# A change to a kernel

A Trainium2 kernel in raw Bass. Each change is traced through the code before it is run; then its result is given, and at the end why.

## The inputs

The reference program's inputs, by name, type and shape:

~~~text
x: float32 [16, 64, 128, 128]
L0_conv_bias: float32 [1, 64, 1, 1]
L0_conv_up_filter: float32 [12, 12]
L0_conv_dn_filter: float32 [12, 12]
L1_conv_ln1_w: float32 [1, 64, 1, 1]
L1_conv_ln1_b: float32 [1, 64, 1, 1]
L1_conv_pw1_w: float32 [128, 64]
L1_conv_pw1_b: float32 [128]
L1_conv_dw_w: float32 [128, 1, 3, 3]
L1_conv_dw_b: float32 [128]
L1_conv_sca_w: float32 [64, 64]
L1_conv_sca_b: float32 [64]
L1_conv_pw2_w: float32 [64, 64]
L1_conv_pw2_b: float32 [64]
L1_conv_ln2_w: float32 [1, 64, 1, 1]
L1_conv_ln2_b: float32 [1, 64, 1, 1]
L1_conv_pw3_w: float32 [128, 64]
L1_conv_pw3_b: float32 [128]
L1_conv_pw4_w: float32 [64, 64]
L1_conv_pw4_b: float32 [64]
L1_conv_beta1: float32 [1, 64, 1, 1]
L1_conv_beta2: float32 [1, 64, 1, 1]
~~~

## The kernel

This version passes the check below. Parts that the changes do not touch are left out, as marked.

~~~python
from contextlib import ExitStack
import concourse.bass as bass
from concourse import mybir
F32 = mybir.dt.float32
F32R = mybir.dt.float32r
BF16 = mybir.dt.bfloat16
I32 = mybir.dt.int32
ALU = mybir.AluOpType
ACT = mybir.ActivationFunctionType
AX = mybir.AxisListType
P = 128
UP = 2 * P
TAPS = 12
PAD_LO = (TAPS - 1) // 2
PAIRS = TAPS + 1
CENTRE = TAPS // 2 - 1
SLOPE = 0.2
GAIN = float(2.0 ** 0.5)
RANK1_TOL = 2.0 ** -21
LN_EPS = 1e-6
def build(nc, x, bias, up_filter, dn_filter, ln1_w, ln1_b, pw1_w, pw1_b, dw_w, dw_b, sca_w, sca_b,
          pw2_w, pw2_b, ln2_w, ln2_b, pw3_w, pw3_b, pw4_w, pw4_b, beta1, beta2, out):
    B, C, H, W = x.shape
    assert (C, H, W) == (64, P, P) and tuple(up_filter.shape) == (TAPS, TAPS)
    IMGS = B * C
    STEPS = IMGS // 2
    HW = H * W
    HALF = HW // 2
    CHUNK_ROWS = 16
    CHUNKS = H // CHUNK_ROWS
    BLOCK_ROWS = 4
    BLOCKS = CHUNK_ROWS // BLOCK_ROWS
    N = BLOCK_ROWS * W
    TAIL = HALF // N
    l0_out = nc.dram_tensor("l0_out", [IMGS, H, W], F32, kind="Internal").ap()
# ... lines 36 to 39 left out
    with ExitStack() as ctx:
        def sb(name, shape, dt=F32):
            return ctx.enter_context(nc.sbuf_tensor(name, shape, dt))
        def sem(name):
            return ctx.enter_context(nc.semaphore(name))
        bank = [ctx.enter_context(nc.psum_tensor(f"bank{i}", [P, 512], F32)) for i in range(8)]
# ... lines 46 to 48 left out
        def prep_only(pattern, **dims):
            n = 1
            for d in dims.values():
                n *= d
            taken[0] += n
            assert taken[0] <= stage_home.shape[-1]
            return stage_home[:, taken[0] - n:taken[0]].rearrange(pattern, **dims)
# ... lines 56 to 63 left out
        BAND = 2 * UP
        tap_of = sb("tap_of", [P, BAND], I32)
        res = sb("res", [P, HALF])
        gate = sb("gate", [P, HALF])
        split = sb("split", [P, 2, CHUNK_ROWS + 2, W + 2], F32R)
        paired = sb("paired", [P, 2, CHUNK_ROWS + 2, W + 2], F32R)
        masked = gate[:, 0:PAIRS * BAND].rearrange("p (t o) -> p t o", t=PAIRS)
        t_out = sb("t_out", [P, 2, 2, N])
        part = sb("part", [P, 4, 2, N], F32R)
        col_pair = sb("col_pair", [P, 2, CHUNK_ROWS, W], F32R)
        band = t_out[:, :, :, :].rearrange("p a b n -> p (a b n)")[:, 0:2 * BAND].rearrange(
            "p (a o) -> p a o", a=2)
        band_hi, band_lo = (part[:, s, :, :].rearrange("p h n -> p (h n)").rearrange("p (a o) -> p a o", a=2)
                            for s in range(2))
        used = {}
        def work(home, pattern, **dims):
            n = 1
            for d in dims.values():
                n *= d
            at = used.get(id(home), 0)
            used[id(home)] = at + n
            assert at + n <= home.shape[-1]
            return home[:, at:at + n].rearrange(pattern, **dims)
# ... lines 87 to 101 left out
        PADW = W + 6
# ... lines 103 to 111 left out
        w_hi = sb("w_hi", [P, 9, P], F32R)
        w_lo_pair = sb("w_lo_pair", [P, 3, P], F32R)
        w_lo_col = sb("w_lo_col", [P, P], F32R)
        w_lo_last = sb("w_lo_last", [P, P], F32R)
# ... lines 116 to 118 left out
        ident = prep_only("p (a b) -> p (a b)", a=1, b=P)
        swap = sb("swap", [P, P])
        diag_of = sb("diag_of", [P, P], I32)
        part_of = sb("part_of", [P, P], I32)
        w_nat = prep_only("p (n a c) -> p n a c", n=5, a=2, c=C)
        dwc = sb("dwc", [P, 9])
        colsum = sb("colsum", [P, 8])
        corr_o = prep_only("p (a b) -> p (a b)", a=1, b=P)
        corr = sb("corr", [P, P])
        corr_part = sb("corr_part", [P, P], BF16)
        edge_cols = sb("edge_cols", [P, BLOCK_ROWS, 2], BF16)
        edge_top = sb("edge_top", [P, W], BF16)
        edge_bottom = sb("edge_bottom", [P, W], BF16)
        wbd2 = sb("wbd2", [P, P])
        wbd2_b = sb("wbd2_b", [P, P])
        wbd3 = sb("wbd3", [P, 2, P])
        wbd3_b = sb("wbd3_b", [P, 2, P])
        wbd4 = sb("wbd4", [P, P])
        wsca = sb("wsca", [P, P])
# ... lines 138 to 142 left out
        col_o = sb("col_o", [P, 4])
# ... lines 144 to 148 left out
        ln2ab = sb("ln2ab", [P, 2])
        bias3 = sb("bias3", [P, 2])
        gsum = sb("gsum", [P, CHUNKS * BLOCKS // 2])
        gtot = sb("gtot", [P, 1])
        attn = sb("attn", [P, 1])
        filt_landed = sem("filt_landed")
        const_landed = sem("const_landed")
        tap_index = sem("tap_index")
        dve_prep = sem("dve_prep")
        taps_ready = sem("taps_ready")
        corr_ready = sem("corr_ready")
        consts_ready = sem("consts_ready")
        bias_spread = sem("bias_spread")
        bands_ready = sem("bands_ready")
        x_landed = [sem(f"x_landed{i}") for i in range(2)]
        x_biased = sem("x_biased")
        x_hi_ready = sem("x_hi_ready")
        x_split = sem("x_split")
        s1_done = sem("s1_done")
# ... lines 168 to 182 left out
        g_zeroed = sem("g_zeroed")
        g_biased = sem("g_biased")
        g_up_done = sem("g_up_done")
        g_scaled = sem("g_scaled")
        g_z_ready = sem("g_z_ready")
        g_down_done = sem("g_down_done")
        g_y_ready = sem("g_y_ready")
        g_stored = [sem(f"g_stored{i}") for i in range(2)]
        pe_prep = sem("pe_prep")
        w1_ready = sem("w1_ready")
        res_landed = [sem(f"res_landed{i}") for i in range(4)]
        stage_landed = [sem(f"stage_landed{i}") for i in range(2)]
        pads_zeroed = sem("pads_zeroed")
        pair_top = sem("pair_top")
        pair_bottom = sem("pair_bottom")
        col_lower = sem("col_lower")
        col_upper = sem("col_upper")
        first_landed = sem("first_landed")
        chunk_landed = [sem(f"chunk_landed{i}") for i in range(2)]
# ... lines 202 to 232 left out
        u2_done = sem("u2_done")
        u1_done = sem("u1_done")
        tgate2_ready = sem("tgate2_ready")
        gate2_ready = sem("gate2_ready")
        pw4_done = sem("pw4_done")
        sum_ready = sem("sum_ready")
        outb_ready = sem("outb_ready")
        out_stored = [sem(f"out_stored{i}") for i in range(2)]
        block = ctx.enter_context(nc.Block())
        def each_step(eng, step, lags):
            def live(g):
                return [0 <= g - lag < STEPS for lag in range(lags)]
            for g in range(8):
                step(g, g // 2, g % 4, live(g))
            with eng.Fori(2, STEPS // 4) as i:
                for k in range(4):
                    step(i * 4 + k, i * 2 + k // 2, k, [True] * lags)
            for g in range(STEPS, STEPS + lags - 1):
                step(g, g // 2, g % 4, live(g))
        UNITS = IMGS // 4
        def each_unit(eng, unit, lag):
            for u in range(4):
                unit(u, u % 2, True, u >= 1)
            with eng.Fori(2, UNITS // 2) as i:
                for k in range(2):
                    unit(i * 2 + k, k, True, True)
            if lag:
                unit(UNITS, 0, False, True)
        def by_rank(eng, separable, general):
            eng.wait_ge(rank_known, 1)
            flag = eng.value_load(is_rank1[0:1, 0:1], min_val=0, max_val=1)
            with eng.If(flag > 0):
                separable()
            with eng.Else():
                general()
        def each_batch(eng, batch):
            batch(0, True, False, B > 1)
            if B > 2:
                batch(1, True, True, True)
            if B > 3:
                with eng.Fori(0, B - 3) as i:
                    batch(i + 2, True, True, True)
            if B > 1:
                batch(B - 1, True, True, False)
            batch(B, False, True, False)
        SLOTS = CHUNKS * BLOCKS
        PW2_AT = 2
        LN2_AT = PW2_AT + TAIL // 2
        FFN_AT = LN2_AT + 3
        BN1_AT = LN2_AT - 1
        LN1_AT = BN1_AT + TAIL
        SPLIT_AT = SLOTS - BLOCKS
        PIECES = ((0, 6), (6, 12), (12, CHUNK_ROWS + 2))
        PIECE_AT = ((0,), (1,), (2,), ())
        def ln2_index(b):
            return 2 * b if not (isinstance(b, int) and b == B) else 2 * B - 1
        @block.sync
        def _(sp):
# ... lines 291 to 295 left out
            def load(u, slot, wait):
                if wait:
                    sp.wait_ge(x_biased, u - 1)
                sp.dma_start(raw[:, slot, :, :], x_rows[:, bass.ds(u * 4, 4), :]).then_inc(x_landed[slot], 16)
            def store(u, slot):
                sp.wait_ge(y_ready, u * 2 + 2)
                sp.dma_start(l0_rows[:, bass.ds(u * 4, 4), :], y[:, slot, :, :]).then_inc(y_stored[slot], 16)
            def load_chunk(b, c, slot, wait=True):
                q = b * CHUNKS + c
                if wait:
# ... lines 306 to 309 left out
                    sp.wait_ge(col_upper, q - 1)
                    sp.sem_inc(sp_waited, 1)
                lo = 1 if c == 0 else 0
                n = CHUNK_ROWS + 2 - lo - (1 if c == CHUNKS - 1 else 0)
# ... lines 314 to 317 left out
            def load_first(biased_count, early):
                if early:
                    for slot in range(2):
                        sp.wait_ge(y_stored[slot], 16 * (C // 8))
                for s in range(2):
                    sp.dma_start(gate[64 * s:64 * s + 64, :], l0_half[s, 0:C, :]).then_inc(first_landed, 16)
                load_chunk(0, 0, 0, False)
                sp.wait_ge(biased_count, UNITS)
                load_chunk(0, 1, 1, False)
            def separable():
                AHEAD = 4
                for u in range(AHEAD + 2):
                    load(u, u % 2, u >= 2)
                    if u >= AHEAD:
                        store(u - AHEAD, u % 2)
                with sp.Fori(3, UNITS // 2) as i:
                    for k in range(2):
                        load(i * 2 + k, k, True)
                        store(i * 2 + k - AHEAD, k)
                load_first(x_biased, True)
                for u in range(UNITS - AHEAD, UNITS):
                    store(u, u % 2)
                for slot in range(2):
                    sp.wait_ge(y_stored[slot], 16 * (UNITS // 2))
            def general():
                def unit(u, slot, now, before):
                    if now:
                        if not (isinstance(u, int) and u < 2):
                            sp.wait_ge(g_biased, u - 1)
                        sp.dma_start(raw2[:, slot, :, :], x_rows[:, bass.ds(u * 4, 4), :]
                                     ).then_inc(g_landed[slot], 16)
                    if before:
                        sp.wait_ge(g_y_ready, u)
                        sp.dma_start(l0_rows[:, bass.ds(u * 4 - 4, 4), :], y2[:, 1 - slot, :, :]
                                     ).then_inc(g_stored[1 - slot], 16)
# ... lines 353 to 357 left out
            def load_stage(b, q):
                slot = q % 2
                sp.wait_ge(bn1_done, b * TAIL + q * 2 - 2)
                sp.sem_inc(sp_waited, 1)
                for s in range(2):
                    sp.dma_start(stage[64 * s:64 * s + 64, slot, :],
                                 l0_half[s, bass.ds(b * C, C), q * 2 * N:(q + 1) * 2 * N]
                                 ).then_inc(stage_landed[slot], 16)
            def load_res(b, q):
                if not (isinstance(b, int) and b == 0):
                    sp.wait_ge(sum_ready, b * TAIL - TAIL + q * 4 + 4)
                    sp.sem_inc(sp_waited, 1)
                for s in range(2):
                    sp.dma_start(res[64 * s:64 * s + 64, q * 4 * N:(q + 1) * 4 * N],
                                 l0_half[s, bass.ds(b * C, C), q * 4 * N:(q + 1) * 4 * N]
                                 ).then_inc(res_landed[q], 16)
            def store_out(b, q):
                slot = q % 2
                sp.wait_ge(outb_ready, b * TAIL + q * 2 + 2)
                sp.sem_inc(sp_waited, 1)
                for s in range(2):
                    sp.dma_start(out_half[s, bass.ds(b * C, C), q * 2 * N:(q + 1) * 2 * N],
                                 t_out[64 * s:64 * s + 64, slot, :, :].rearrange("p a n -> p (a n)")
                                 ).then_inc(out_stored[slot], 16)
            def batch(b, conv, tail, nxt):
                def stages(*parts):
                    for q in parts if nxt else ():
                        load_stage(b + 1, q)
                def stores(*parts):
                    for q in parts if tail else ():
                        store_out(b - 1, q)
                def residuals(*parts):
                    for q in parts if conv else ():
                        load_res(b, q)
# ... lines 392 to 423 left out
        def _(pool):
            for lo, n, base, step, per_row in ((0, UP, PAD_LO + 1, -1, 2), (UP, P, PAD_LO, -2, 1),
                                               (UP + P, P, P + PAD_LO, -2, 1)):
                pool.iota(tap_of[:, lo:lo + n], [[step, n]], base=base,
                          channel_multiplier=per_row).then_inc(tap_index, 1)
            pool.iota(diag_of[:, :], [[-1, P]], base=0, channel_multiplier=1).then_inc(tap_index, 1)
            for n, at in enumerate(range(0, P, 32)):
                pool.wait_ge(tap_index, 4 + n)
                pool.iota(part_of[at:at + 32, :], [[0, P]], base=0, channel_multiplier=1).then_inc(tap_index, 1)
            pool.wait_ge(tap_index, 8)
            pool.memset(col_pair[:, :, :, 0:1].bitcast(F32), 0.0).then_inc(tap_index, 1)
            pool.memset(corr_o[:, :], 0.0).then_inc(tap_index, 1)
            pool.memset(wbd2[:, :], 0.0).then_inc(tap_index, 1)
            pool.memset(wbd3[:, :, :], 0.0).then_inc(tap_index, 1)
            pool.memset(wbd4[:, :], 0.0).then_inc(tap_index, 1)
            pool.wait_ge(filt_landed, 48)
            for b in range(1, B):
                pool.tensor_copy(bias_bc[:, b, :], bias_bc[:, 0, :]).then_inc(bias_spread, 1)
            if B > 1:
                pool.wait_ge(bias_spread, B - 1)
            bias_flat = bias_bc[:, :, :].rearrange("p b c -> p (b c)")
            def separable():
                def unit(u, slot, now, before):
                    pool.wait_ge(x_landed[slot], (u - slot) * 8 + 16)
                    pool.tensor_tensor(biased[:, slot, :, :], raw[:, slot, :, :],
                                       bias_flat[:, bass.ds(u * 4, 4)].unsqueeze(2).to_broadcast([P, 4, W]),
                                       ALU.add).then_inc(x_biased, 1)
                    pool.wait_ge(x_hi_ready, u + 1)
                    pool.tensor_tensor(x_lo[:, slot, :, :], biased[:, slot, :, :], x_hi[:, slot, :, :],
                                       ALU.subtract).then_inc(x_split, 1)
                each_unit(pool, unit, False)
                pool.wait_ge(s4_done, STEPS)
            def general():
                pool.memset(x_pad[:, :, :, :], 0.0).then_inc(g_zeroed, 1)
                pool.memset(z_pad[:, :, :, :, :, :], 0.0).then_inc(g_zeroed, 1)
                pool.wait_ge(g_zeroed, 2)
                def unit(u, slot, now, before):
                    pool.wait_ge(g_landed[slot], (u - slot) * 8 + 16)
                    if not (isinstance(u, int) and u < 2):
                        pool.wait_ge(g_up_done, u * 4 - 4)
                    pool.tensor_tensor(x_pad[:, slot, :, 3:3 + W], raw2[:, slot, :, :],
                                       bias_flat[:, bass.ds(u * 4, 4)].unsqueeze(2).to_broadcast([P, 4, W]),
                                       ALU.add).then_inc(g_biased, 1)
                each_unit(pool, unit, False)
            by_rank(pool, separable, general)
# ... lines 469 to 473 left out
            def split_lo(b, c, piece):
                slot, q = c % 2, b * CHUNKS + c
                lo, hi = PIECES[piece]
                if c == 0:
                    lo = max(lo, 1)
                if c == CHUNKS - 1:
                    hi = min(hi, CHUNK_ROWS + 1)
                if piece == 0:
                    pool.wait_ge(split_hi, q + 1)
                pool.tensor_tensor(split[C:P, slot, lo:hi, 1:W + 1], rawc[C:P, slot, lo:hi, :],
                                   split[C:P, slot, lo:hi, 1:W + 1], ALU.subtract).then_inc(split_done, 1)
                pool.wait_ge(split_done, q * len(PIECES) + piece + 1)
            def tail_lo(source, hi_ready, n, slot, done):
                pool.wait_ge(hi_ready, n + 1)
                pool.tensor_tensor(part[:, slot, 1, :], source, part[:, slot, 0, :],
                                   ALU.subtract).then_inc(done, 1)
                pool.wait_ge(done, n + 1)
            for piece in range(len(PIECES)):
# ... lines 492 to 512 left out
        def _(pe):
            def parts(t, a, lo, n):
                return t[:, a, lo:lo + n]
            def step(g, u, k, live):
                if live[2]:
# ... lines 518 to 523 left out
                    for m in range(2):
                        for n, (xp, wp) in enumerate(((x_hi, band_lo), (x_hi, band_hi), (x_lo, band_hi))):
                            mm = nc.tensor.matmul(bank[0][:, m * UP:(m + 1) * UP], xp[:, slot, pos + m, :],
                                                  parts(wp, 0, 0, UP), start=(m == 0 and n == 0),
                                                  stop=(n == 2), skip_group_check=True)
                    mm.then_inc(s1_done, 1)
                if live[3]:
                    h, par = g - 3, (k - 3) % 2
                    pe.wait_ge(s1_out, h + 1)
                    for c in range(2):
                        if not (isinstance(h, int) and h < 1):
                            pe.wait_ge(z_ready, h * 2 - 1 + c)
                        for n, (wp, dp) in enumerate(((band_lo, s1_hi), (band_hi, s1_hi), (band_hi, s1_lo))):
                            mm = nc.tensor.matmul(bank[1 + c][:, :], parts(wp, 1, c * P, P),
                                                  dp[:, par, :, :].rearrange("p m u -> p (m u)"),
                                                  start=(n == 0), stop=(n == 2))
                        mm.then_inc(s2_done, 1)
                if live[4]:
                    h, par = g - 4, k % 2
# ... lines 543 to 546 left out
                    for n in range(8):
                        r, m, c = n // 4, n // 2 % 2, n % 2
                        mm = nc.tensor.matmul(acc[:, r, m, :], z[:, par, c, m, r * P:(r + 1) * P],
                                              parts(band, 1, UP + c * P, P),
                                              start=(n == 0), stop=(c == 1), skip_group_check=True)
                    mm.then_inc(s3_done, 1)
                if live[5]:
                    h, par = g - 5, (k - 5) % 2
                    pe.wait_ge(s3_out, h + 1)
                    if not (isinstance(h, int) and h < 1):
                        pe.wait_ge(y_ready, h)
                    for r in range(2):
                        for n, (wp, dp) in enumerate(((band_lo, s3_hi), (band_hi, s3_hi), (band_hi, s3_lo))):
                            mm = nc.tensor.matmul(bank[4][:, 0:2 * W], parts(wp, 0, UP + r * P, P),
                                                  dp[:, par, r, :], start=(r == 0 and n == 0),
                                                  stop=(r == 1 and n == 2))
                    mm.then_inc(s4_done, 1)
            for t in range(9):
                pe.wait_ge(taps_ready, t + 1)
                if t >= 1:
                    pe.wait_ge(w1_ready, t)
                nc.tensor.matmul(bank[5][:, 0:P], masked[:, t, 0:P], ident[:, :],
                                 start=True, stop=True).then_inc(pe_prep, 1)
            pe.wait_ge(corr_ready, 1)
            nc.tensor.matmul(bank[6][:, 0:P], corr_o[:, :], ident[:, :], start=True, stop=True)
            nc.tensor.matmul(bank[6][:, P:2 * P], w_nat[:, 1, :, :].rearrange("p a c -> p (a c)"),
                             ident[:, :], start=True, stop=True)
            for n, at in ((2, 2 * P), (3, 2 * P + C), (4, 3 * P)):
                mm = nc.tensor.matmul(bank[6][:, at:at + C], w_nat[0:C, n, :, :].rearrange("p a c -> p (a c)"),
                                      ident[0:C, 0:C], start=True, stop=True)
            mm.then_inc(pe_prep, 1)
            def separable():
                pe.wait_ge(bands_ready, 1)
                each_step(pe, step, 6)
            def general():
                pe.wait_ge(g_bands, 1)
                pe.wait_ge(g_zeroed, 2)
                def unit(u, slot, now, before):
                    if now:
                        pe.wait_ge(g_biased, u + 1)
                        for q in range(2):
                            for h in range(2):
# ... lines 589 to 592 left out
                                for t in taps:
                                    at = 3 + (t + q - 6) // 2
                                    mm = nc.tensor.matmul(acc[:, :], band2[:, t, h * P:(h + 1) * P],
                                                          x_pad[:, slot, :, at:at + W],
                                                          start=(t == q), stop=(t == taps[-1]))
                                mm.then_inc(g_up_done, 1)
                    if before:
                        pe.wait_ge(g_z_ready, u * 4)
# ... lines 601 to 603 left out
                        for t in range(PAIRS):
                            q = (t + 1) % 2
                            at = 3 + (t - 5 - q) // 2
                            for h in range(2):
# ... lines 608 to 610 left out
                                n += 1
                        mm.then_inc(g_down_done, 1)
                each_unit(pe, unit, True)
            by_rank(pe, separable, general)
            def conv_block(b, i):
# ... lines 616 to 623 left out
                if not (isinstance(b, int) and b == 0 and i < 3):
                    pe.wait_ge(gate_done, n - (1, 1, 4)[i] if i < 3 else n - 2)
                acc = bank[i % 3]
                def window(tile, t):
                    lo = BLOCK_ROWS * j + t // 3
                    return tile[:, slot, lo:lo + BLOCK_ROWS, t % 3:t % 3 + W]
# ... lines 630 to 645 left out
                for t in range(9):
                    mm = nc.tensor.matmul(acc[:, :], w_hi[:, t, :], window(split, t), start=False,
                                          stop=(t == 8), skip_group_check=True)
                mm.then_inc(conv_done, 1)
            def swap_stats(n):
                pe.wait_ge(mv_ready, n + 1)
                nc.tensor.matmul(bank[7][:, 0:2], swap[:, :], mv[:, :], start=True,
                                 stop=True).then_inc(mv_swapped, 1)
# ... lines 654 to 656 left out
            def three_terms(acc, w, data):
                nc.tensor.matmul(acc[:, :], w[:, 1, :], data[:, 0, :], start=True, stop=False)
                nc.tensor.matmul(acc[:, :], w[:, 0, :], data[:, 0, :], start=False, stop=False)
                return nc.tensor.matmul(acc[:, :], w[:, 0, :], data[:, 1, :], start=False, stop=True)
            def pw2_block(b, j):
                if j >= 2:
                    pe.wait_ge(x2_ready, b * TAIL + j - 1)
                elif not (isinstance(b, int) and b == 0):
                    pe.wait_ge(sum_ready, b * TAIL - 1 + j)
                pe.wait_ge(gate_parts, b * TAIL + j + 1)
                three_terms(bank[3 + j % 2], w2_part, part[:, j % 4, :, :]).then_inc(pw2_done, 1)
# ... lines 668 to 712 left out
            def col_load(n, src, lo=0):
                for s in range(2):
                    act.dma_start(col[64 * s:64 * s + 64, n:n + 1], src[lo:lo + C, :]).then_inc(const_landed, 16)
# ... lines 716 to 762 left out
            def general():
                act.wait_ge(g_zeroed, 2)
                def unit(u, slot, now, before):
                    for n in range(4):
                        q, h = n // 2, n % 2
                        act.wait_ge(g_up_done, u * 4 + n + 1)
                        if n == 0 and not (isinstance(u, int) and u < 2):
                            act.wait_ge(g_down_done, u - 1)
                        nc.scalar.activation(z_pad[:, slot, q, h, :, 3:3 + W],
                                             bank[n][:, :].rearrange("p (m w) -> p m w", w=W),
                                             ACT.Copy, scale=SLOPE).then_inc(g_scaled, 1)
                each_unit(act, unit, False)
            by_rank(act, lambda: each_step(act, step, 6), general)
            act.wait_ge(consts_ready, 1)
            def norm_chunk(b, c):
                slot = c % 2
                lo, hi = (1 if c == 0 else 0), CHUNK_ROWS + (1 if c == CHUNKS - 1 else 2)
                act.wait_ge(chunk_landed[slot], b * (16 * CHUNKS) + (c - slot) * 16 + 32)
                flat = rawc[:, slot, lo:hi, :].rearrange("p r w -> p (r w)")
                nc.scalar.activation(flat, flat, ACT.Identity, bias=ln1ab[:, 1:2],
                                     scale=ln1ab[:, 0:1]).then_inc(chunk_normed, 1)
            def pair_chunk(b, c):
                slot, q = c % 2, b * CHUNKS + c
                lo, hi = (1 if c == 0 else 0), CHUNK_ROWS + (1 if c == CHUNKS - 1 else 2)
                act.wait_ge(chunk_normed, q + 1)
                if not (isinstance(b, int) and b == 0 and c < 2):
                    act.wait_ge(conv_done, (q - 1) * BLOCKS)
                nc.scalar.activation(paired[0:C, slot, lo:hi, 1:W + 1], rawc[0:C, slot, lo:hi, :],
                                     ACT.Copy).then_inc(pair_top, 1)
            def col_chunk(b, c):
                slot = c % 2
                rows = CHUNK_ROWS - (1 if c == CHUNKS - 1 else 0)
                nc.scalar.activation(col_pair[0:C, slot, 0:rows, 1:W], rawc[0:C, slot, 2:2 + rows, 0:W - 1],
                                     ACT.Copy).then_inc(col_lower, 1)
            def gate_block(b, i):
                n = b * SLOTS + i
                act.wait_ge(conv_done, n + 1)
                if not (isinstance(b, int) and b == 0 and i < 2):
                    act.wait_ge(gate_done, n - 1)
                nc.scalar.activation(t_gate[:, i % 2, :], bank[i % 3][C:P, :], ACT.Identity,
                                     bias=col_o[C:P, 2:3]).then_inc(tgate_ready, 1)
            def sqrt_var(n):
                act.wait_ge(var_ready, n + 1)
                nc.scalar.activation(lnt[:, 4:5], lnt[:, 3:4], ACT.Sqrt).then_inc(std_ready, 1)
            def gate_hi(b, j):
                if j >= 4:
                    act.wait_ge(pw2_done, b * TAIL + j - 3)
                nc.scalar.activation(part[:, j % 4, 0, :], gate[:, j * N:(j + 1) * N],
                                     ACT.Copy).then_inc(gate_hi_ready, 1)
            def x2_hi(b, j):
                act.wait_ge(x2_ready, b * TAIL + (TAIL if j < 2 else j + 1))
                if j >= 2:
                    act.wait_ge(u1_done, b * TAIL + j - 1)
                nc.scalar.activation(part[:, j % 2, 0, :], res[:, j * N:(j + 1) * N],
                                     ACT.Copy).then_inc(x2_hi_ready, 1)
# ... lines 818 to 886 left out
        def _(dve):
            made = [0]
            def prep(ins):
                made[0] += 1
                ins.then_inc(dve_prep, 1)
                dve.wait_ge(dve_prep, made[0])
            dve.wait_ge(filt_landed, 48)
            prep(nc.vector.memset(factor[:, :, :], 0.0))
# ... lines 895 to 919 left out
            dve.sem_inc(rank_known, 1)
            dve.wait_ge(tap_index, 13)
            for a in range(2):
                for lo, hi, f in ((0, UP, 0), (UP, BAND, 1)):
                    for t in range(PAIRS):
                        ins = nc.vector.tensor_scalar(masked[:, t, lo:hi], tap_of[:, lo:hi], float(t),
                                                      pairs[:, 2 * f + a, t:t + 1], ALU.is_equal, ALU.mult)
                    prep(ins)
                prep(nc.vector.tensor_reduce(band[:, a, :], masked[:, :, :].rearrange("p t o -> p o t"),
                                             AX.X, ALU.add))
            prep(nc.vector.tensor_copy(band_hi[:, :, :], band[:, :, :]))
            prep(nc.vector.tensor_tensor(band_lo[:, :, :], band[:, :, :], band_hi[:, :, :], ALU.subtract))
            dve.sem_inc(bands_ready, 1)
            prep(nc.vector.tensor_scalar(ident[:, :], diag_of[:, :], 0.0, None, ALU.is_equal))
            prep(nc.vector.tensor_scalar(swap[:, :], diag_of[:, :], float(C), None, ALU.is_equal))
            prep(nc.vector.tensor_scalar(corr[:, :], diag_of[:, :], float(-C), None, ALU.is_equal))
            prep(nc.vector.tensor_tensor(swap[:, :], swap[:, :], corr[:, :], ALU.add))
            dve.wait_ge(const_landed, 16 * 35)
            for t in range(9):
                prep(nc.vector.tensor_scalar(masked[:, t, 0:P], w_nat[:, 0, :, :].rearrange("p a c -> p (a c)"),
                                             dwc[:, t:t + 1], None, ALU.mult))
                dve.sem_inc(taps_ready, 1)
            def tap_sum(n, view, negate=False):
                prep(nc.vector.tensor_reduce(colsum[:, 0:1], view, AX.X, ALU.add, negate=negate))
                prep(nc.vector.tensor_tensor(corr_o[:, n:n + 1], colsum[:, 0:1], col_o[:, 1:2], ALU.mult))
            for n, view in enumerate((dwc[:, 0:3], dwc[:, 6:9], dwc[:, 0:9:3], dwc[:, 2:9:3])):
                tap_sum(n, view)
                prep(nc.vector.tensor_scalar(corr_o[:, n:n + 1], corr_o[:, n:n + 1], -1.0, None, ALU.mult))
            for n, t in enumerate((0, 2, 6, 8)):
                tap_sum(4 + n, dwc[:, t:t + 1])
            for at in (32, 64):
                prep(nc.vector.tensor_copy(corr_o[:, at:at + 8], corr_o[:, 0:8]))
            prep(nc.vector.tensor_reduce(colsum[:, 0:1], dwc[:, :], AX.X, ALU.add))
            prep(nc.vector.scalar_tensor_tensor(out=col_o[:, 2:3], in0=colsum[:, 0:1], scalar=col_o[:, 1:2],
                                                in1=col_o[:, 0:1], op0=ALU.mult, op1=ALU.add))
            dve.sem_inc(corr_ready, 1)
            def where(dst, n):
                return nc.vector.tensor_scalar(dst, part_of[:, 0:1] if dst.shape[-1] == 1 else part_of[:, :],
                                               float(n), None, ALU.is_equal)
            prep(where(edge_top[:, :], 0))
            prep(where(edge_bottom[:, :], 1))
            for dst, corners in ((edge_top, (4, 5)), (edge_bottom, (6, 7))):
                for at, n in zip((0, W - 1), corners):
                    prep(where(colsum[:, 0:1], n))
                    prep(nc.vector.tensor_tensor(dst[:, at:at + 1], dst[:, at:at + 1], colsum[:, 0:1], ALU.add))
            for r in range(BLOCK_ROWS):
                for s in range(2):
                    prep(where(edge_cols[:, r, s:s + 1], 2 + s))
            prep(nc.vector.memset(w_lo_last[:, :].bitcast(F32), 0.0))
            for t in range(9):
                dve.wait_ge(pe_prep, t + 1)
                prep(nc.vector.tensor_copy(w_hi[:, t, :], bank[5][:, 0:P]))
                lanes = slice(C, P) if t in (3, 4, 5, 7) else slice(0, C)
                low = w_lo_pair[lanes, t % 3, :] if t < 6 else w_lo_col[lanes, :] if t < 8 else w_lo_last[lanes, :]
                nc.vector.tensor_tensor(low, bank[5][lanes, 0:P], w_hi[lanes, t, :],
                                        ALU.subtract).then_inc(w1_ready, 1)
            dve.wait_ge(pe_prep, 10)
            prep(nc.vector.tensor_copy(corr[:, :], bank[6][:, 0:P]))
            prep(nc.vector.tensor_copy(corr_part[:, :], corr[:, :]))
            for first in (32, 64):
                for at in range(first, 96, 32):
                    lanes = slice(at, at + 32)
                    prep(nc.vector.tensor_tensor(corr[lanes, :], corr[lanes, :], corr_part[lanes, :], ALU.subtract))
                    prep(nc.vector.tensor_copy(corr_part[lanes, :], corr[lanes, :]))
            for s in range(2):
                lanes, own = slice(64 * s, 64 * s + 64), slice(64 * s, 64 * s + 64)
                for o in range(2):
                    prep(nc.vector.tensor_copy(wbd3[lanes, o, own], bank[6][lanes, P + C * o:P + C * o + C]))
                prep(nc.vector.tensor_copy(wbd2[lanes, own], bank[6][lanes, 2 * P:2 * P + C]))
                prep(nc.vector.tensor_copy(wbd4[lanes, own], bank[6][lanes, 2 * P + C:3 * P]))
                prep(nc.vector.tensor_scalar(wsca[:, own], bank[6][:, 3 * P:3 * P + C], 1.0 / HW, None, ALU.mult))
            prep(nc.vector.tensor_copy(w4_part[:, 0, :], wbd4[:, :]))
            prep(nc.vector.tensor_tensor(w4_part[:, 1, :], wbd4[:, :], w4_part[:, 0, :], ALU.subtract))
            prep(nc.vector.tensor_tensor(colsum[:, 1:2], col[:, PW2B:PW2B + 1], col[:, BETA1:BETA1 + 1], ALU.mult))
            prep(nc.vector.scalar_tensor_tensor(out=col[:, OUTB:OUTB + 1], in0=col[:, PW4B:PW4B + 1],
                                                scalar=col[:, BETA2:BETA2 + 1], in1=colsum[:, 1:2],
                                                op0=ALU.mult, op1=ALU.add))
            dve.sem_inc(consts_ready, 1)
            def step(g, u, k, live):
                if live[2]:
                    h, par = g - 2, k % 2
                    dve.wait_ge(s1_hi_ready, h + 1)
                    nc.vector.tensor_tensor(s1_lo[:, par, :, :].rearrange("p m u -> p (m u)"), bank[0][:, :],
                                            s1_hi[:, par, :, :].rearrange("p m u -> p (m u)"),
                                            ALU.subtract).then_inc(s1_out, 1)
                if live[3]:
                    h, par = g - 3, (k - 3) % 2
# ... lines 1007 to 1010 left out
                if live[4]:
                    h, par = g - 4, k % 2
                    dve.wait_ge(s3_hi_ready, h + 1)
                    nc.vector.tensor_tensor(s3_lo[:, par, :, :].rearrange("p r n -> p (r n)"), bank[3][:, :],
                                            s3_hi[:, par, :, :].rearrange("p r n -> p (r n)"),
                                            ALU.subtract).then_inc(s3_out, 1)
                if live[5]:
                    h, kk = g - 5, (k - 5) % 4
# ... lines 1019 to 1024 left out
            def general():
                made2 = [0]
                def link(ins):
                    made2[0] += 1
                    ins.then_inc(g_chain, 1)
                    dve.wait_ge(g_chain, made2[0])
                link(nc.vector.memset(filt_pad[:, :, :, :], 0.0))
# ... lines 1032 to 1063 left out
            def bn_first(j):
                if j == 0:
                    dve.wait_ge(first_landed, 32)
                nc.vector.bn_stats(stats1[:, j, :], gate[:, j * N:(j + 1) * N]).then_inc(bn1_done, 1)
            def separable():
                def step_and_stats(g, u, k, live):
                    step(g, u, k, live)
                    if isinstance(g, int) and g >= STEPS:
                        for j in range(4 * (g - STEPS), min(4 * (g - STEPS) + 4, TAIL)):
                            bn_first(j)
                each_step(dve, step_and_stats, 6)
            def general_and_stats():
                general()
                for j in range(TAIL):
                    bn_first(j)
            by_rank(dve, separable, general_and_stats)
            CHAIN = 9
            def halves_stats(n, stats):
                dve.sem_inc(stats_made, 1)
                nc.vector.bn_aggr(mv[:, :], stats[:, :, :].rearrange("p a b -> p (a b)")).then_inc(mv_ready, 1)
            def norm_coefs(n, w, b_, ab, ready):
                count = [0]
                def link(ins):
                    count[0] += 1
                    ins.then_inc(ln_chain, 1)
                    dve.wait_ge(ln_chain, n * CHAIN + count[0])
                dve.wait_ge(mv_ready, n + 1)
# ... lines 1091 to 1094 left out
                link(nc.vector.tensor_scalar(lnt[:, 1:2], lnt[:, 1:2], 0.5, LN_EPS, ALU.mult, ALU.add))
                nc.vector.tensor_tensor(lnt[:, 3:4], lnt[:, 1:2], lnt[:, 2:3], ALU.add).then_inc(var_ready, 1)
                dve.wait_ge(std_ready, n + 1)
                link(nc.vector.reciprocal(lnt[:, 5:6], lnt[:, 4:5]))
# ... lines 1099 to 1103 left out
            def bn1(b, j):
                slot = j // 2 % 2
                if j % 2 == 0:
                    dve.wait_ge(stage_landed[slot], (b - 1) * (8 * TAIL) + (j // 4 + 1) * 32)
                nc.vector.bn_stats(stats1[:, j, :], stage[:, slot, j % 2 * N:(j % 2 + 1) * N]
                                   ).then_inc(bn1_done, 1)
# ... lines 1110 to 1124 left out
            def pair_chunk(b, c):
                slot, q = c % 2, b * CHUNKS + c
                hi = CHUNK_ROWS + (1 if c == CHUNKS - 1 else 2)
                nc.vector.tensor_copy(paired[C:P, slot, 0:hi - 1, 1:W + 1],
                                      rawc[C:P, slot, 1:hi, :]).then_inc(pair_bottom, 1)
                rows = CHUNK_ROWS - (1 if c == CHUNKS - 1 else 0)
                nc.vector.tensor_copy(col_pair[C:P, slot, 0:rows, :],
                                      rawc[C:P, slot, 2:2 + rows, :]).then_inc(col_upper, 1)
            def gate_block(b, i, tail):
                n = b * SLOTS + i
                half, at = i // TAIL, i % TAIL
                dve.wait_ge(tgate_ready, n + 1)
                if tail and half == 0:
                    dve.wait_ge(gate_parts, (b - 1) * TAIL + at + 1)
                lanes = slice(64 * half, 64 * half + 64)
                nc.vector.scalar_tensor_tensor(
                    out=gate[lanes, at * N:(at + 1) * N], in0=bank[i % 3][0:C, :], scalar=col_o[0:C, 2:3],
                    in1=t_gate[:, i % 2, :], op0=ALU.add, op1=ALU.mult,
                    accum_out=gsum[lanes, at:at + 1]).then_inc(gate_done, 1)
# ... lines 1144 to 1156 left out
            def gate_ffn(b, j):
                n = b * TAIL + j
                dve.wait_ge(tgate2_ready, n + 1)
                dve.wait_ge(u1_done, n + 1)
                if not (isinstance(b, int) and b == 0 and j < 2):
                    dve.wait_ge(gate2_parts, n - 1)
                nc.vector.scalar_tensor_tensor(out=gate2[:, j % 2, :], in0=bank[6][:, :],
                                               scalar=bias3[:, 0:1], in1=t_gate2[:, j % 2, :],
                                               op0=ALU.add, op1=ALU.mult).then_inc(gate2_ready, 1)
            def add_ffn(b, o):
                slot = o // 2 % 2
                dve.wait_ge(pw4_done, b * TAIL + o + 1)
                if o % 2 == 0 and not (isinstance(b, int) and b == 0 and o < 4):
                    dve.wait_ge(out_stored[slot], b * (8 * TAIL) + o // 4 * 32)
                nc.vector.scalar_tensor_tensor(out=t_out[:, slot, o % 2, :], in0=bank[3 + o % 2][:, :],
                                               scalar=col[:, BETA2:BETA2 + 1],
                                               in1=res[:, o * N:(o + 1) * N],
                                               op0=ALU.mult, op1=ALU.add).then_inc(sum_ready, 1)
# ... lines 1175 to 1232 left out
NAMES = ["x", "L0_conv_bias", "L0_conv_up_filter", "L0_conv_dn_filter", "L1_conv_ln1_w", "L1_conv_ln1_b",
# ... lines 1234 to 1236 left out
def kernel(**inputs):
# ... lines 1238 to 1242 left out
    for name in NAMES:
        a = np.ascontiguousarray(inputs[name])
        arrays[f"in_{name}"] = a
        args.append(nc.dram_tensor(f"in_{name}", a.shape, mybir.dt.from_np(a.dtype), kind="ExternalInput").ap())
    shape = inputs["x"].shape
    args.append(nc.dram_tensor("out_y", shape, F32, kind="ExternalOutput").ap())
# ... lines 1249 to 1252 left out
~~~

## The check

Each version is built for the chip and then run in the instruction-level simulator with its race detector on. The run must end, and the outputs must be finite and agree with the reference within bounds. A version can fail by a data race, a semaphore race, a deadlock, NaN or inf, wrong values, a read of memory that it has not written, or a refusal by the build. The simulator fills memory that was never written with NaN and refuses most reads of bytes that still belong to an earlier tile. The race detector takes semaphore waits and drains, with what follows from them, as order. Queue order serves between TensorE's matmuls and transposes, except in the row-tile case below; on another engine it does not order a compute instruction's write after an earlier compute instruction's read, whatever the distance. It also counts as data races, when nothing orders them, two engines on one PSUM bank and 32-partition quadrant, reads included; two matmuls from different row tiles of one tiling mode into one bank and quadrant; and two Pool instructions in which different Q7 cores both read or both write the same 16 partitions, the cores being counted from each operand's start partition. A wait on an engine's compute instruction covers its earlier compute instructions. Most reads of SBUF or PSUM bytes last written under another tensor's name are refused, padding included.

## Change 1, to the kernel above

~~~diff
--- before.py
+++ after.py
@@ -70,6 +70,7 @@
         masked = gate[:, 0:PAIRS * BAND].rearrange("p (t o) -> p t o", t=PAIRS)
         t_out = sb("t_out", [P, 2, 2, N])
         part = sb("part", [P, 4, 2, N], F32R)
+        tapped = gate[:, PAIRS * BAND:PAIRS * BAND + 9 * P].rearrange("p (t o) -> p t o", t=9)
         col_pair = sb("col_pair", [P, 2, CHUNK_ROWS, W], F32R)
         band = t_out[:, :, :, :].rearrange("p a b n -> p (a b n)")[:, 0:2 * BAND].rearrange(
             "p (a o) -> p a o", a=2)
@@ -155,6 +156,7 @@
         const_landed = sem("const_landed")
         tap_index = sem("tap_index")
         dve_prep = sem("dve_prep")
+        pool_prep = sem("pool_prep")
         taps_ready = sem("taps_ready")
         corr_ready = sem("corr_ready")
         consts_ready = sem("consts_ready")
@@ -189,7 +191,6 @@
         g_y_ready = sem("g_y_ready")
         g_stored = [sem(f"g_stored{i}") for i in range(2)]
         pe_prep = sem("pe_prep")
-        w1_ready = sem("w1_ready")
         res_landed = [sem(f"res_landed{i}") for i in range(4)]
         stage_landed = [sem(f"stage_landed{i}") for i in range(2)]
         pads_zeroed = sem("pads_zeroed")
@@ -239,6 +240,8 @@
         outb_ready = sem("outb_ready")
         out_stored = [sem(f"out_stored{i}") for i in range(2)]
         block = ctx.enter_context(nc.Block())
+        def tap_bank(t):
+            return bank[5 + t // 4][:, t % 4 * P:t % 4 * P + P]
         def each_step(eng, step, lags):
             def live(g):
                 return [0 <= g - lag < STEPS for lag in range(lags)]
@@ -436,6 +439,47 @@
             pool.memset(wbd2[:, :], 0.0).then_inc(tap_index, 1)
             pool.memset(wbd3[:, :, :], 0.0).then_inc(tap_index, 1)
             pool.memset(wbd4[:, :], 0.0).then_inc(tap_index, 1)
+            made = [0]
+            def prep(ins):
+                made[0] += 1
+                ins.then_inc(pool_prep, 1)
+                pool.wait_ge(pool_prep, made[0])
+            pool.wait_ge(tap_index, 13)
+            prep(nc.gpsimd.tensor_scalar(ident[:, :], diag_of[:, :], 0.0, None, ALU.is_equal))
+            prep(nc.gpsimd.tensor_scalar(swap[:, :], diag_of[:, :], float(C), None, ALU.is_equal))
+            prep(nc.gpsimd.tensor_scalar(corr[:, :], diag_of[:, :], float(-C), None, ALU.is_equal))
+            prep(nc.gpsimd.tensor_tensor(swap[:, :], swap[:, :], corr[:, :], ALU.add))
+            pool.wait_ge(const_landed, 16 * 35)
+            for t in range(9):
+                prep(nc.gpsimd.tensor_scalar(tapped[:, t, :], w_nat[:, 0, :, :].rearrange("p a c -> p (a c)"),
+                                             dwc[:, t:t + 1], None, ALU.mult))
+            pool.sem_inc(taps_ready, 1)
+            def sum_taps(taps):
+                prep(nc.gpsimd.tensor_copy(colsum[:, 0:1], dwc[:, taps[0]:taps[0] + 1]))
+                for t in taps[1:]:
+                    prep(nc.gpsimd.tensor_tensor(colsum[:, 0:1], colsum[:, 0:1], dwc[:, t:t + 1], ALU.add))
+            for n, taps in enumerate(((0, 1, 2), (6, 7, 8), (0, 3, 6), (2, 5, 8), (0,), (2,), (6,), (8,))):
+                sum_taps(taps)
+                prep(nc.gpsimd.tensor_tensor(corr_o[:, n:n + 1], colsum[:, 0:1], col_o[:, 1:2], ALU.mult))
+            prep(nc.gpsimd.tensor_scalar(corr_o[:, 0:4], corr_o[:, 0:4], -1.0, None, ALU.mult))
+            for at in (32, 64):
+                prep(nc.gpsimd.tensor_copy(corr_o[:, at:at + 8], corr_o[:, 0:8]))
+            sum_taps(range(9))
+            prep(nc.gpsimd.tensor_tensor(col_o[:, 2:3], colsum[:, 0:1], col_o[:, 1:2], ALU.mult))
+            prep(nc.gpsimd.tensor_tensor(col_o[:, 2:3], col_o[:, 2:3], col_o[:, 0:1], ALU.add))
+            pool.sem_inc(corr_ready, 1)
+            def where(dst, n):
+                return nc.gpsimd.tensor_scalar(dst, part_of[:, 0:1] if dst.shape[-1] == 1 else part_of[:, :],
+                                               float(n), None, ALU.is_equal)
+            prep(where(edge_top[:, :], 0))
+            prep(where(edge_bottom[:, :], 1))
+            for dst, corners in ((edge_top, (4, 5)), (edge_bottom, (6, 7))):
+                for at, n in zip((0, W - 1), corners):
+                    prep(where(colsum[:, 0:1], n))
+                    prep(nc.gpsimd.tensor_tensor(dst[:, at:at + 1], dst[:, at:at + 1], colsum[:, 0:1], ALU.add))
+            for r in range(BLOCK_ROWS):
+                for s in range(2):
+                    prep(where(edge_cols[:, r, s:s + 1], 2 + s))
             pool.wait_ge(filt_landed, 48)
             for b in range(1, B):
                 pool.tensor_copy(bias_bc[:, b, :], bias_bc[:, 0, :]).then_inc(bias_spread, 1)
@@ -561,18 +605,16 @@
                                                   dp[:, par, r, :], start=(r == 0 and n == 0),
                                                   stop=(r == 1 and n == 2))
                     mm.then_inc(s4_done, 1)
+            pe.wait_ge(taps_ready, 1)
             for t in range(9):
-                pe.wait_ge(taps_ready, t + 1)
-                if t >= 1:
-                    pe.wait_ge(w1_ready, t)
-                nc.tensor.matmul(bank[5][:, 0:P], masked[:, t, 0:P], ident[:, :],
+                nc.tensor.matmul(tap_bank(t), tapped[:, t, :], ident[:, :],
                                  start=True, stop=True).then_inc(pe_prep, 1)
             pe.wait_ge(corr_ready, 1)
-            nc.tensor.matmul(bank[6][:, 0:P], corr_o[:, :], ident[:, :], start=True, stop=True)
-            nc.tensor.matmul(bank[6][:, P:2 * P], w_nat[:, 1, :, :].rearrange("p a c -> p (a c)"),
+            nc.tensor.matmul(bank[7][:, P:2 * P], corr_o[:, :], ident[:, :], start=True, stop=True)
+            nc.tensor.matmul(bank[7][:, 2 * P:3 * P], w_nat[:, 1, :, :].rearrange("p a c -> p (a c)"),
                              ident[:, :], start=True, stop=True)
-            for n, at in ((2, 2 * P), (3, 2 * P + C), (4, 3 * P)):
-                mm = nc.tensor.matmul(bank[6][:, at:at + C], w_nat[0:C, n, :, :].rearrange("p a c -> p (a c)"),
+            for n, dst in ((2, bank[7][:, 3 * P:3 * P + C]), (3, bank[7][:, 3 * P + C:4 * P]), (4, bank[4][:, 0:C])):
+                mm = nc.tensor.matmul(dst, w_nat[0:C, n, :, :].rearrange("p a c -> p (a c)"),
                                       ident[0:C, 0:C], start=True, stop=True)
             mm.then_inc(pe_prep, 1)
             def separable():
@@ -930,51 +972,15 @@
             prep(nc.vector.tensor_copy(band_hi[:, :, :], band[:, :, :]))
             prep(nc.vector.tensor_tensor(band_lo[:, :, :], band[:, :, :], band_hi[:, :, :], ALU.subtract))
             dve.sem_inc(bands_ready, 1)
-            prep(nc.vector.tensor_scalar(ident[:, :], diag_of[:, :], 0.0, None, ALU.is_equal))
-            prep(nc.vector.tensor_scalar(swap[:, :], diag_of[:, :], float(C), None, ALU.is_equal))
-            prep(nc.vector.tensor_scalar(corr[:, :], diag_of[:, :], float(-C), None, ALU.is_equal))
-            prep(nc.vector.tensor_tensor(swap[:, :], swap[:, :], corr[:, :], ALU.add))
-            dve.wait_ge(const_landed, 16 * 35)
-            for t in range(9):
-                prep(nc.vector.tensor_scalar(masked[:, t, 0:P], w_nat[:, 0, :, :].rearrange("p a c -> p (a c)"),
-                                             dwc[:, t:t + 1], None, ALU.mult))
-                dve.sem_inc(taps_ready, 1)
-            def tap_sum(n, view, negate=False):
-                prep(nc.vector.tensor_reduce(colsum[:, 0:1], view, AX.X, ALU.add, negate=negate))
-                prep(nc.vector.tensor_tensor(corr_o[:, n:n + 1], colsum[:, 0:1], col_o[:, 1:2], ALU.mult))
-            for n, view in enumerate((dwc[:, 0:3], dwc[:, 6:9], dwc[:, 0:9:3], dwc[:, 2:9:3])):
-                tap_sum(n, view)
-                prep(nc.vector.tensor_scalar(corr_o[:, n:n + 1], corr_o[:, n:n + 1], -1.0, None, ALU.mult))
-            for n, t in enumerate((0, 2, 6, 8)):
-                tap_sum(4 + n, dwc[:, t:t + 1])
-            for at in (32, 64):
-                prep(nc.vector.tensor_copy(corr_o[:, at:at + 8], corr_o[:, 0:8]))
-            prep(nc.vector.tensor_reduce(colsum[:, 0:1], dwc[:, :], AX.X, ALU.add))
-            prep(nc.vector.scalar_tensor_tensor(out=col_o[:, 2:3], in0=colsum[:, 0:1], scalar=col_o[:, 1:2],
-                                                in1=col_o[:, 0:1], op0=ALU.mult, op1=ALU.add))
-            dve.sem_inc(corr_ready, 1)
-            def where(dst, n):
-                return nc.vector.tensor_scalar(dst, part_of[:, 0:1] if dst.shape[-1] == 1 else part_of[:, :],
-                                               float(n), None, ALU.is_equal)
-            prep(where(edge_top[:, :], 0))
-            prep(where(edge_bottom[:, :], 1))
-            for dst, corners in ((edge_top, (4, 5)), (edge_bottom, (6, 7))):
-                for at, n in zip((0, W - 1), corners):
-                    prep(where(colsum[:, 0:1], n))
-                    prep(nc.vector.tensor_tensor(dst[:, at:at + 1], dst[:, at:at + 1], colsum[:, 0:1], ALU.add))
-            for r in range(BLOCK_ROWS):
-                for s in range(2):
-                    prep(where(edge_cols[:, r, s:s + 1], 2 + s))
             prep(nc.vector.memset(w_lo_last[:, :].bitcast(F32), 0.0))
             for t in range(9):
                 dve.wait_ge(pe_prep, t + 1)
-                prep(nc.vector.tensor_copy(w_hi[:, t, :], bank[5][:, 0:P]))
+                prep(nc.vector.tensor_copy(w_hi[:, t, :], tap_bank(t)))
                 lanes = slice(C, P) if t in (3, 4, 5, 7) else slice(0, C)
                 low = w_lo_pair[lanes, t % 3, :] if t < 6 else w_lo_col[lanes, :] if t < 8 else w_lo_last[lanes, :]
-                nc.vector.tensor_tensor(low, bank[5][lanes, 0:P], w_hi[lanes, t, :],
-                                        ALU.subtract).then_inc(w1_ready, 1)
+                prep(nc.vector.tensor_tensor(low, tap_bank(t)[lanes, :], w_hi[lanes, t, :], ALU.subtract))
             dve.wait_ge(pe_prep, 10)
-            prep(nc.vector.tensor_copy(corr[:, :], bank[6][:, 0:P]))
+            prep(nc.vector.tensor_copy(corr[:, :], bank[7][:, P:2 * P]))
             prep(nc.vector.tensor_copy(corr_part[:, :], corr[:, :]))
             for first in (32, 64):
                 for at in range(first, 96, 32):
@@ -984,10 +990,10 @@
             for s in range(2):
                 lanes, own = slice(64 * s, 64 * s + 64), slice(64 * s, 64 * s + 64)
                 for o in range(2):
-                    prep(nc.vector.tensor_copy(wbd3[lanes, o, own], bank[6][lanes, P + C * o:P + C * o + C]))
-                prep(nc.vector.tensor_copy(wbd2[lanes, own], bank[6][lanes, 2 * P:2 * P + C]))
-                prep(nc.vector.tensor_copy(wbd4[lanes, own], bank[6][lanes, 2 * P + C:3 * P]))
-                prep(nc.vector.tensor_scalar(wsca[:, own], bank[6][:, 3 * P:3 * P + C], 1.0 / HW, None, ALU.mult))
+                    prep(nc.vector.tensor_copy(wbd3[lanes, o, own], bank[7][lanes, 2 * P + C * o:2 * P + C * o + C]))
+                prep(nc.vector.tensor_copy(wbd2[lanes, own], bank[7][lanes, 3 * P:3 * P + C]))
+                prep(nc.vector.tensor_copy(wbd4[lanes, own], bank[7][lanes, 3 * P + C:4 * P]))
+                prep(nc.vector.tensor_scalar(wsca[:, own], bank[4][:, 0:C], 1.0 / HW, None, ALU.mult))
             prep(nc.vector.tensor_copy(w4_part[:, 0, :], wbd4[:, :]))
             prep(nc.vector.tensor_tensor(w4_part[:, 1, :], wbd4[:, :], w4_part[:, 0, :], ALU.subtract))
             prep(nc.vector.tensor_tensor(colsum[:, 1:2], col[:, PW2B:PW2B + 1], col[:, BETA1:BETA1 + 1], ALU.mult))
~~~

### Trace

1. The hunks, in order.
- New view `tapped` of `gate`, nine blocks of 128 columns behind `masked`.
- Semaphore `pool_prep` added, `w1_ready` removed.
- `tap_bank(t)`: bank `5 + t // 4`, columns `t % 4 * 128` onward.
- Pool takes over `ident`, `swap`, `corr`, the taps, `colsum`, `corr_o`, `col_o[:, 2:3]` and the edge tiles. It increments `taps_ready` once and `corr_ready` once.
- PE waits `taps_ready >= 1`, writes nine taps to `tap_bank(t)` without the `w1_ready` wait, and moves the later products from bank 6 to banks 7 and 4.
- DVE loses the moved block and reads `tap_bank(t)`, bank 7 and bank 4. The subtract goes through `prep`.

2. `tapped` bounds. `PAIRS * BAND` = 13 × 512 = 6656, and 6656 + 9 × 128 = 7808. `HALF` = 16384 / 2 = 8192, so the view fits. DVE's `masked` covers columns 0 to 6655, disjoint from 6656 to 7807. Pool writes each `tapped[:, t, :]` under the name `gate` before `pool.sem_inc(taps_ready, 1)`, and each write is completed by `prep`. PE's read follows `pe.wait_ge(taps_ready, 1)`. No SBUF tensor is added.

3. The later overwrite of `gate`. With `early` set, `load_first` DMAs into all of `gate` after `sp.wait_ge(y_stored[slot], 16 * (C // 8))`. Those stores wait on `y_ready`, whose producer is left out and is not guessed at. The printed PE code places `step` after the tap matmuls in its queue. No fault is visible on the printed lines.

4. Pool operands. `diag_of`, `part_of`, `w_nat`, `dwc`, `colsum`, `col_o`, `corr_o` and the edge tiles are all SBUF and all start at partition 0 with 128 partitions, so each Q7 core stays on its own 16 partitions. No Pool instruction names a bank. `pool.wait_ge(tap_index, 13)` matches 3 + 1 + 4 iotas and 5 memsets = 13, which covers `diag_of`, `part_of` and the zeroed `corr_o`. `w_nat`, `dwc` and `col_o[:, 0:2]` are read after `pool.wait_ge(const_landed, 16 * 35)`, the wait that moved with the block. Every `prep` waits for its own instruction, so the `colsum` chain is ordered. Whether the build accepts `is_equal` with an int32 input and a float output on GpSimd, the Trainium skill does not say; this stays open as a build risk.

5. Tap banks by hand.
- t = 0: bank 5, columns 0 to 127; t = 1, 2, 3: bank 5, columns 128 to 511.
- t = 4: bank 6, columns 0 to 127; t = 5, 6, 7: bank 6, columns 128 to 511.
- t = 8: bank 7, columns 0 to 127.
After `corr_ready`, bank 7 gets columns 128 to 255 (`corr_o`), 256 to 383, 384 to 447 and 448 to 511, and bank 4 gets columns 0 to 63. All addresses are disjoint and inside 512. Each matmul has `start=True, stop=True`; the Trainium skill, page "PSUM — Partial Sum Buffer", states that such a start clears the written-bits and leaves the data, so the earlier taps keep their values. Outputs are `[128, 128]` or `[128, 64]`, so each covers all four quadrants.

6. What orders PE's writes against DVE's reads of one bank? PE's loop is now
`nc.tensor.matmul(tap_bank(t), tapped[:, t, :], ident[:, :], start=True, stop=True).then_inc(pe_prep, 1)`
with no wait inside. DVE runs `dve.wait_ge(pe_prep, t + 1)` and then `tensor_copy(w_hi[:, t, :], tap_bank(t))`.
- t = 0: DVE waits `pe_prep >= 1`, which covers matmul 0 alone, and reads bank 5, columns 0 to 127, partitions 0 to 127. Matmuls 1, 2 and 3 write bank 5 on the same quadrants.
- Is the read ordered after those writes? DVE's earlier waits are `filt_landed`, `tap_index >= 13`, `dve_prep`, and those of lines 895 to 919, which are left out and precede the taps in a part the change does not touch. None printed involves PE, and `pe_prep >= 2` is only awaited on the next trip.
- Is the read ordered before those writes? The line that did so, `pe.wait_ge(w1_ready, t)`, is removed, and the subtract now increments `dve_prep`, on which PE has no printed wait. PE's only wait before matmul 1 is `taps_ready`, which comes from Pool.
- t = 3: `pe_prep >= 4` covers all four writes to bank 5, so this trip is clean.
- t = 4, 5, 6: the same open pair on bank 6 against matmuls up to 7; t = 7 is clean.
- t = 8: `pe_prep >= 9`, DVE reads bank 7, columns 0 to 127. PE's following writes to bank 7 wait only on `corr_ready`, now raised by Pool. Before the change DVE raised it and the products went to another bank than the taps. This pair is unordered too.
The same PSUM page states that different columns of one bank and quadrant still collide, and the check counts two engines on one bank and quadrant as a data race. PE may well finish all nine matmuls in time before DVE leaves its band building, but for such a pair the detector takes only waits and drains, with what follows from them, as order. The pair at t = 0 has no ordering wait in either direction: a PSUM bank conflict.

7. Reads after `dve.wait_ge(pe_prep, 10)`. The tenth increment sits on the last matmul, into bank 4, and covers the earlier ones. The offsets match step 5: `corr` from 128 to 255, `wbd3` from 256 + 64·o, `wbd2` from 384, `wbd4` from 448, `wsca` from bank 4, columns 0 to 63. Values agree with the old layout.

8. DVE writes to tiles Pool touched. `corr` is last read by Pool in the `swap` add, before `taps_ready`; DVE's write follows `pe_prep >= 10`, which follows `taps_ready` through PE. Closed. `colsum[:, 1:2]` on DVE and `colsum[:, 0:1]` on Pool are different bytes, so the `where` loop does not clash with it.

9. Bank 4 reuse. PE's `step` writes `bank[4][:, 0:2 * W]` after `pe.wait_ge(s3_out, h + 1)`. `s3_out` is incremented by a DVE instruction later in DVE's stream than the `prep`-completed `wsca` read, so the write follows the read. In `general`, the lines that name the bank for the down pass are left out; the printed wait `g_z_ready` precedes them.

10. Edge tiles and `swap`. Pool completes them by `prep` before its `x_biased` or `g_zeroed` increments. The edge tiles' readers in `conv_block` are left out; no printed line shows an unordered read. `col_o[:, 2:3]` is finished before `corr_ready`, which reaches `consts_ready` through `pe_prep >= 10`, and ACT waits on `consts_ready`.

11. Deadlock. Pool's new block waits on DMAs and itself, PE on Pool, DVE on PE. No cycle is formed by the printed waits, and `taps_ready` and `corr_ready` each have one increment and one wait for 1.

12. Weighing. A build refusal of a GpSimd operand form would come first but is only possible, with no printed rule broken. The conflict of step 6 lacks an ordering wait on every schedule and lies in the preparation phase, ahead of all later work. The forecast is a data race on bank 5 between DVE's copy of tap 0 and PE's matmuls for taps 1 to 3, with the same fault on banks 6 and 7 behind it.

Verdict before the run: it fails with a data race (chance of passing: 4 in 100).

### Result

The version failed with a data race.

~~~text
PsumBankConflict: PSUM bank conflict (core 0): DVE READ(bank5) and the earlier PE WRITE(bank5) both use PSUM bank 5, partitions 0-31, and nothing orders them: the earlier instruction is PE instruction #4 and engine DVE is only synchronized with PE instructions through #1.
Prior Instruction I-2281 :  PE Matmult out=[dt.float32@bank5_set+384:[[512, 128], [1, 128]]] in=[dt.float32@stage_set+864:[[2048, 128], [1, 128]], dt.float32@gate_set+7040:[[8192, 128], [1, 128]]] start_tensor_calc=True stop_tensor_calc=True tile_size=(128, 128) tile_position=(0, 0)  update:S[pe_prep]++1
Current Instruction I-8810 : DVE TensorCopy wait:S[pe_prep]>=1 out=[dt.float32r@w_hi_set:[[1152, 128], [1, 128]]] in=[dt.float32@bank5_set:[[512, 128], [1, 128]]]  update:S[dve_prep]++1
~~~

## Trying a fix

Step 6 found it: PE #4 is tap 3, writing `bank5` +384 from `gate` 7040 = 6656 + 3·128; DVE's tap 0 copy waits `pe_prep` >= 1, reaching #1 only. DVE must await each bank's last matmul: 4, 8 and, for bank 7, 10.

~~~diff
--- before.py
+++ after.py
@@ -975,5 +975,5 @@
             prep(nc.vector.memset(w_lo_last[:, :].bitcast(F32), 0.0))
             for t in range(9):
-                dve.wait_ge(pe_prep, t + 1)
+                dve.wait_ge(pe_prep, (4, 8, 10)[t // 4])
                 prep(nc.vector.tensor_copy(w_hi[:, t, :], tap_bank(t)))
                 lanes = slice(C, P) if t in (3, 4, 5, 7) else slice(0, C)
~~~

Four increments cover bank 5, eight cover bank 6, and the tenth covers banks 7 and 4, so every DVE read follows all preparation writes to its bank. PE's tap and product matmuls wait only on Pool's two semaphores, so the higher counts close no cycle. What remains is a fault the stop hid, likely in left-out readers of the edge tiles or reuse of `gate`; steps 8 to 10 make that a small risk. Chance of passing: 88 in 100.

The patched version passed the check.

The run confirms that waits for 4, 8 and 10 order the bank reads in the simulator; the patched version was not run on a chip. It is a cure. DVE on bank 5 may still overlap PE on bank 6, but no longer PE on bank 5; for tap 8 it also waits for bank 4's product, as bank 7's last matmul has no increment of its own. The later `dve.wait_ge(pe_prep, 10)` is now redundant.

## Why change 1 failed

The rule is in the check's description and in the Trainium skill, page "PSUM — Partial Sum Buffer": two engines on one bank and quadrant must be ordered, even at different columns.

Before the change, `pe.wait_ge(w1_ready, t)` held each next tap matmul until DVE had finished with bank 5, and bank 6 was read only after `pe_prep` reached 10.

By that page a chip is harmed whenever the accesses overlap in time, with mostly wrong reads and a `PSUM_COLLISION` error, which can be absent near the edge of the overlap; this was not run on a chip.

The trace in hindsight. Step 6 decided it, and it holds.

The second faults it named, on bank 6 (t = 4, 5, 6) and bank 7 (t = 8), were not reported because the run stopped earlier; the patched version does not have them. The build doubt of step 4 about `is_equal` on GpSimd is settled: the build accepted it. Steps 3, 9 and 10 rested partly on left-out lines; the patched version keeps those accesses, which closes them for the simulator only, and only on the `by_rank` branch or branches that the check ran.

To carry over. When several matmul results are packed into one PSUM bank and the back-wait from the reader to PE is dropped, check that each read is ordered after every write into the same bank and quadrant that is not itself ordered after the read, not only after the write of the columns it reads.
